# A change to a kernel

A Trainium2 kernel in raw Bass. Each change is traced through the code before it is run; then its result is given, and at the end why.

## The inputs

From the reference program:

~~~python
kernel_name = 'mk_conv_preact_d4_conv_nhwc64_99d737'
~~~

The reference program's inputs, by name, type and shape:

~~~text
x: float32 [4, 128, 64, 64]
L0_conv_W_in: float32 [256, 64]
L0_conv_conv_w: float32 [128, 4]
L0_conv_conv_b: float32 [128]
L0_conv_W_x: float32 [36, 128]
L0_conv_W_dt: float32 [128, 4]
L0_conv_b_dt: float32 [128]
L0_conv_A_log: float32 [128, 16]
L0_conv_Dp: float32 [128]
L0_conv_W_out: float32 [64, 128]
L1_conv_W_in: float32 [256, 64]
L1_conv_conv_w: float32 [128, 4]
L1_conv_conv_b: float32 [128]
L1_conv_W_x: float32 [36, 128]
L1_conv_W_dt: float32 [128, 4]
L1_conv_b_dt: float32 [128]
L1_conv_A_log: float32 [128, 16]
L1_conv_Dp: float32 [128]
L1_conv_W_out: float32 [64, 128]
L2_conv_conv_w: float32 [16, 128]
L2_conv_W1: float32 [3456, 3456]
L2_conv_b1: float32 [3456]
L2_conv_W2: float32 [3456, 3328]
L2_conv_b2: float32 [3328]
L2_conv_out_w: float32 [128, 13]
~~~

## The kernel

This version passes the check below. Parts that the changes do not touch are left out, as marked.

~~~python
import concourse.bass as bass
from concourse import mybir
from contextlib import ExitStack
fp32 = mybir.dt.float32
fp32r = mybir.dt.float32r
fp16 = mybir.dt.float16
bf16 = mybir.dt.bfloat16
ALU = mybir.AluOpType
ACT = mybir.ActivationFunctionType
AX = mybir.AxisListType
EXP_LN_TABLES = "natural_log_exp_and_others"
P = 128
B, T, N, F = 4, 128, 64, 64
PIX = N * F
G = F // 2
D = 128
S = 16
R = 4
TAPS = 4
BANK = 512
def wait(eng, sem, value):
    if isinstance(value, int) and value <= 0:
        return
    eng.wait_ge(sem, value)
# ... lines 25 to 137 left out
        self.rows = shared[0:1, 2 * N:2 * N + 4 * F].rearrange("p (k f) -> p k f", k=2)
# ... lines 139 to 197 left out
        at = j % B * G + g
# ... lines 199 to 278 left out
def prepare(nc, sem, ins, X, C, Ms, norm, s_x):
    with Memory(nc, "start") as m:
# ... lines 281 to 303 left out
        with nc.Block() as block:
# ... lines 305 to 312 left out
            def _(pool):
# ... lines 314 to 319 left out
                for part in range(2):
                    if part:
                        pool.wait_ge(s_done, part + 1)
                    nc.gpsimd.affine_select(out=rows, in_=rows, compare_op=ALU.not_equal, fill=1.0,
                                            base=-BLOCK * part, pattern=[[-1, S], [0, P]],
# ... lines 325 to 329 left out
            def _(act):
                col = lambda a: a.rearrange("(p o) -> p o", o=1)
                for i in range(2):
                    W = {k: ins[f"L{i}_conv_{k}"] for k in WEIGHTS}
# ... lines 334 to 350 left out
            def _(dve):
                def scale_taps(i):
                    twice = lambda a: a.unsqueeze(1).to_broadcast([P, 2, F])
                    dve.wait_ge(s_load[i], len(WEIGHTS) * 16)
                    for k in range(TAPS):
                        nc.vector.tensor_scalar(taps[i][:, TAPS - 1 - k, :, :], twice(w_in[i][:, 0, :]),
                                                cw[i][:, k:k + 1], None, ALU.mult).then_inc(s_taps[i], 1)
                    nc.vector.tensor_copy(taps[i][:, TAPS, :, :], twice(w_in[i][:, 1, :])).then_inc(s_taps[i], 1)
                    M = Ms[i]
                    nc.vector.tensor_scalar(M["diag_Dp"][:, :], C["ident"][:, :], dp[i][:, 0:1], None, ALU.mult)
                    dve.wait_ge(s_exp[i], 1)
                    nc.vector.tensor_scalar(M["A"][:, :], M["A"][:, :], -1.0, None, ALU.mult)
                def copy_turned(i):
                    M = Ms[i]
                    dve.wait_ge(s_turn[i], 5)
                    nc.vector.tensor_copy(wdt_t[i][:, :], turn_ps[i][0:R, dt_at:dt_at + D]).then_inc(s_wdt[i], 1)
                    nc.vector.tensor_copy(M["w_u"][:, :], tap_ps[i][:, 0:TAPS * D])
                    nc.vector.tensor_copy(M["w_z"][:, :], turn_ps[i][:, z_at:z_at + D])
                    for part in range(4):
                        c_from = x_at + R + part // 2 * S
                        nc.vector.tensor_copy(M["w_bc"][:, part * 2 * S:part * 2 * S + S],
                                              turn_ps[i][:, c_from:c_from + S])
                        nc.vector.tensor_copy(M["w_bc"][:, part * 2 * S + S:(part + 1) * 2 * S],
                                              turn_ps[i][:, x_at + R:x_at + R + S])
                    nc.vector.tensor_copy(M["w_out"][:, :], turn_ps[i][:, out_at:out_at + F])
                    dve.wait_ge(s_fused[i], 1)
                    nc.vector.tensor_copy(M["w_dt"][:, :], f_ps[i][:, 0:D])
                nc.vector.memset(C["one"][:, :], 1.0).then_inc(s_one, 1)
                dve.wait_ge(s_done, 1)
                scale_taps(0)
                dve.wait_ge(s_x[0], 16)
                norm.vector_stats(dve, 0)
                copy_turned(0)
                scale_taps(1)
                copy_turned(1)
                nc.vector.tensor_scalar(C["minus"][:, :], C["ident"][:, :], -1.0, None, ALU.mult)
                dve.wait_ge(s_done, 3)
                for i, unit in enumerate(DVE_UNITS):
                    nc.vector.tensor_copy(C["pick"][:, i * P:(i + 1) * P], pick[:, unit * P:(unit + 1) * P])
            @block.tensor
            def _(pe):
                ident = C["ident"]
                pe.wait_ge(s_done, 1)
                def turn(i):
                    pe.wait_ge(s_load[i], len(WEIGHTS) * 16)
                    pe.wait_ge(s_taps[i], TAPS + 1)
                    for k in range(TAPS):
                        last = nc.tensor.transpose(tap_ps[i][:, k * D:(k + 1) * D],
                                                   taps[i][:, k, :, :].rearrange("p c f -> p (c f)"), ident[:, :])
                    last.then_inc(s_turn[i], 1)
                    to = turn_ps[i]
                    nc.tensor.transpose(to[:, z_at:z_at + D], taps[i][:, TAPS, :, :].rearrange("p c f -> p (c f)"),
                                        ident[:, :]).then_inc(s_turn[i], 1)
                    nc.tensor.transpose(to[:, x_at:x_at + R + 2 * S], wx[i][:, :],
                                        ident[0:R + 2 * S, 0:R + 2 * S]).then_inc(s_turn[i], 1)
                    nc.tensor.transpose(to[0:R, dt_at:dt_at + D], wdt[i][:, :], ident[:, :]).then_inc(s_turn[i], 1)
                    nc.tensor.transpose(to[:, out_at:out_at + F], wout[i][:, :], ident[0:F, 0:F]).then_inc(s_turn[i], 1)
                def fuse(i):
                    pe.wait_ge(s_wdt[i], 1)
                    nc.tensor.matmul(f_ps[i][:, 0:D], wx[i][0:R, :], wdt_t[i][:, :], start=True,
                                     stop=True).then_inc(s_fused[i], 1)
                turn(0)
                pe.wait_ge(s_one, 1)
                norm.sum(pe, sum_ps[0], 0, 0)
                fuse(0)
                norm.sum(pe, sum_ps[1], 0, 1)
                turn(1)
                norm.sum(pe, sum_ps[0], 0, 2)
                fuse(1)
CHUNK_N = 8
PER_IMAGE = N // CHUNK_N
CHUNKS = B * PER_IMAGE
TOTAL = 2 * CHUNKS
LAST = TOTAL - 1
COLS = CHUNK_N * F
HALF = CHUNK_N // 2 * T
TOK = 2 * HALF
BLOCK = 2 * S
LAG = 3
PAIRS, DECAYS, STATES, C_ROWS = 2, 4, 4, 4
C_AT = 2 * BLOCK
GATE_AT, OUT_AT, ADD_AT = 2, 14, 15
C_WRITE_AT = 8
POOL_UNITS = (2, 4, 6, 8, 10)
DVE_UNITS = tuple(s for s in range(S) if s not in POOL_UNITS)
B_ROWS, DRIVE_AHEAD, B_LOAD_AHEAD = 5, 2, 2
NORM_AT = [None] + [5 * (j - 1) for j in range(1, B)] + [PER_IMAGE * (j - B + 2) + 1 for j in range(B, 2 * B)]
NORM_JOB = {first + phase: (j, phase) for j, first in enumerate(NORM_AT) if first is not None for phase in range(5)}
SECOND_STATS = {4: 1, 10: 2, 13: 3}
SUM_AT, SUMS = 14, {0: 0, 1: 1, 3: 2}
ACT_AT = ({}, {1: 0, 6: 1, 7: 2}, {1: 3, 2: 4, 6: 5, 13: 6}, {6: 7, 7: 8}, {1: 9})
POOL_AT = ({}, {3: 0, 10: 1}, {8: 2, 10: 3, 15: 4}, {1: 5}, {})
STAT_UNITS = (2, 6, 7, 10, 13, 14, 15, 16)
def stat_at(c, s):
    if s == 0:
        c, s = c - 1, S
    if s not in STAT_UNITS or c <= PER_IMAGE:
        return None
    j, slot = divmod((c - PER_IMAGE - 1) * len(STAT_UNITS) + STAT_UNITS.index(s), 2 * G)
    return (j + B, slot) if j < B else None
def mamba_layers(nc, sem, tag, X, C, Ms, norm, s_x):
    c_dram = nc.dram_tensor(f"{tag}_c_rows", (2, BLOCK, TOK), fp32, kind="Internal").ap()
    with Memory(nc, tag) as m:
        xt = m.sb("xt", [P, HALF])
        zero = m.sb("zero", [P, CHUNK_N])
        u = m.sb("u", [P, 2, TOK])
        dt = m.sb("dt", [P, 2, TOK])
        dtu = m.sb("dtu", [P, 2, TOK])
        sz = m.sb("sz", [P, 2, TOK])
        bc = m.sb("bc", [P, 2, TOK], fp32r)
        c_out = m.sb("c_out", [P, TOK])
        decay = m.sb("decay", [P, DECAYS, TOK])
        state = m.sb("state", [P, STATES, TOK])
        c_row = m.sb("c_row", [P, C_ROWS, TOK])
        b_row = m.sb("b_row", [P, B_ROWS, TOK])
        yz = m.sb("yz", [P, TOK])
        b_ps = [m.ps(f"b_ps{i}", [P, TOK]) for i in range(PAIRS)]
        y_ps = m.ps("y_ps", [P, TOK])
        prep_ps = m.ps("prep_ps", [P, TOK])
        spare_ps = prep_ps[:, BANK:TOK]
        s_turn = sem(f"{tag}_x_turned")
        s_edge = sem(f"{tag}_edges_cleared")
        s_xt = sem(f"{tag}_xt_ready")
        s_pu = sem(f"{tag}_u_product")
        s_u = sem(f"{tag}_u_ready")
        s_pbc = sem(f"{tag}_bc_product")
        s_rest = sem(f"{tag}_bc_rest")
        s_hi = sem(f"{tag}_bc_high")
        s_cc = sem(f"{tag}_c_copied")
        s_lo = sem(f"{tag}_bc_low")
        s_cw = sem(f"{tag}_c_written")
        s_pdt = sem(f"{tag}_dt_matmul")
        s_dt = sem(f"{tag}_dt_ready")
        s_dtu = sem(f"{tag}_dtu_ready")
        s_pz = sem(f"{tag}_z_product")
        s_sz = sem(f"{tag}_silu_z_ready")
        s_zero = sem(f"{tag}_starts_cleared")
        s_b = sem(f"{tag}_b_row")
        s_decay = sem(f"{tag}_decay_ready")
        s_drive = sem(f"{tag}_drive_ready")
        s_scan = sem(f"{tag}_state_ready")
        s_brow = [sem(f"{tag}_b_row_loaded_{i}") for i in range(B_ROWS)]
        s_start = sem(f"{tag}_start_cleared")
        s_bdrive = sem(f"{tag}_pool_drive_ready")
        s_crow = [sem(f"{tag}_c_row_loaded_{i}") for i in range(C_ROWS)]
        s_hc = sem(f"{tag}_hc_ready")
        s_y = sem(f"{tag}_y_summed")
        s_yz = sem(f"{tag}_yz_ready")
        s_out = sem(f"{tag}_out_product")
        s_add = sem(f"{tag}_x_updated")
        def weights(c):
            return Ms[c // CHUNKS]
        def columns(c):
            c %= CHUNKS
            return slice(c * COLS, (c + 1) * COLS)
        def half(h):
            return slice(h * HALF, (h + 1) * HALF)
        def by_dve(c, s):
            return c * len(DVE_UNITS) + sum(1 for k in DVE_UNITS if k <= s)
        def by_pool(c, s):
            return c * len(POOL_UNITS) + sum(1 for k in POOL_UNITS if k <= s)
        def b_slot(s):
            return POOL_UNITS.index(s)
        def rows(h):
            return slice(h * F, (h + 1) * F)
        def write_c(sp, n, par):
            wait(sp, s_cc, n + 1)
# ... lines 518 to 573 left out
        def pe_rows(pe, c, par, s):
# ... lines 575 to 577 left out
            if s in POOL_UNITS:
# ... lines 579 to 648 left out
        def act_unit(act, c, par, s):
# ... lines 650 to 657 left out
            if s in POOL_UNITS:
# ... lines 659 to 666 left out
        def dve_drive(dve, c, par, s):
            if s in POOL_UNITS:
# ... lines 669 to 674 left out
        def dve_scan(dve, c, par, s):
# ... lines 676 to 678 left out
            if s in POOL_UNITS:
# ... lines 680 to 691 left out
        def pool_prep(pool, n, par, k):
            if k == 13:
# ... lines 694 to 696 left out
                wait(pool, s_bdrive, len(POOL_UNITS) * (n - 1))
                nc.gpsimd.tensor_tensor(dtu[:, par, :], dt[:, par, :], u[:, par, :], ALU.mult).then_inc(s_dtu, 1)
        def pool_drive(pool, c, par, s):
            if s == POOL_UNITS[0]:
# ... lines 701 to 730 left out
        def behind(c, par, s, lag):
            if s >= lag:
                return c, par, s - lag
            return None if is_first(c) else (c - 1, 1 - par, S + s - lag)
        def sp_unit(sp, c, par, s, prep):
            load_c(sp, c, par, s)
            if s + B_LOAD_AHEAD in POOL_UNITS:
# ... lines 738 to 740 left out
        def pe_unit(pe, c, par, s, prep):
            pe_rows(pe, c, par, s)
            late = behind(c, par, s, LAG)
# ... lines 744 to 747 left out
            if s == OUT_AT and not is_first(c):
# ... lines 749 to 763 left out
        def pool_unit(pool, c, par, s, prep):
            late = behind(c, par, s, 1)
# ... lines 766 to 769 left out
            if s + DRIVE_AHEAD in POOL_UNITS:
# ... lines 771 to 776 left out
        with nc.Block() as block:
# ... lines 778 to 811 left out
            def _(pool):
                nc.gpsimd.memset(zero[:, :], 0.0).then_inc(s_edge, 1)
                for slot in range(DECAYS):
                    nc.gpsimd.memset(decay[:, slot, :].rearrange("p (q t) -> p q t", t=T)[:, :, 0:1],
# ... lines 816 to 826 left out
HID = TOP * P + L
# ... lines 828 to 836 left out
def top_blocks(nc, sem, tag, X, C, W, scale_g, bias_g):
    rec_dram = nc.dram_tensor(f"{tag}_rec", (3, 2, ROWS, WCOLS), bf16, kind="Internal").ap()
    with Memory(nc, tag) as m:
# ... lines 840 to 843 left out
        def slot(i):
# ... lines 845 to 849 left out
        def load_tile(sp, i):
# ... lines 851 to 854 left out
            sp.dma_start(slot(i)[:, 0:hi - lo], W[w][k * P:(k + 1) * P, lo:hi],
                         max_dma_last_dim=8192).then_inc(s_ring[i % (2 * WSLOTS)], 16)
        with Memory(nc, tag + "a") as a:
# ... lines 858 to 870 left out
            count = a.sb("count", [P, TOP])
# ... lines 872 to 915 left out
            with nc.Block() as block:
# ... lines 917 to 1059 left out
                def _(pe):
                    ident = C["ident"]
                    def turn(i):
                        wait(pe, s_flat, i + 1)
                        wait(pe, s_xtc, i - 1)
                        for part in range(4):
                            last = nc.tensor.transpose(xt_ps[i % 2][:, part * P:(part + 1) * P],
                                                       flat[:, i % FLAT, part * P:(part + 1) * P], ident[:, :])
# ... lines 1068 to 1112 left out
        with Memory(nc, tag + "b") as b_:
# ... lines 1114 to 1157 left out
            with nc.Block() as block:
                @block.sync
                def _(sp):
# ... lines 1161 to 1165 left out
                    for part, ready in ((0, s_high), (1, s_mid), (2, s_low)):
                        sp.wait_ge(ready, len(pieces(OUT)))
                        for c, width in ((0, WCOLS), (1, OUT - WCOLS)):
                            sp.dma_start(rec_dram[part, c, :, 0:width],
                                         rec[part][c * ROWS:(c + 1) * ROWS, 0:width]).then_inc(s_kept[part], 16)
                    load_grid(sp, 0)
                @block.tensor
                def _(pe):
                    def product(first, lhs, width):
# ... lines 1175 to 1182 left out
                        for k in range(KT):
# ... lines 1184 to 1186 left out
                            for i, c, at, n in spans:
                                last = nc.tensor.matmul(acc[i][lanes[c], 0:n], lhs(k),
                                                        slot(first + 2 * k + c)[:, i * BANK:i * BANK + n],
# ... lines 1190 to 1193 left out
                    ready = {j: max(x for x, (i, lo, hi, n) in enumerate(pieces(HID)) if i * BANK + lo < (j + 1) * P
                                    and i * BANK + hi > j * P) + 1 for j in range(16)}
                    for j in range(16):
                        pe.wait_ge(s_relu, ready[j])
# ... lines 1198 to 1319 left out
def small_attentions(nc, sem, tag, C, scales, kept):
# ... lines 1321 to 1334 left out
    with Memory(nc, tag) as m:
# ... lines 1336 to 1358 left out
        s_eh = sem(f"{tag}_exp_high")
# ... lines 1360 to 1362 left out
        s_pv = sem(f"{tag}_values_added")
# ... lines 1364 to 1390 left out
        def pe_scores(pe, r):
# ... lines 1392 to 1396 left out
            for kb in range(blocks[j]):
                step = scores_before[r] + kb
                keys = slice(kb * width[j], (kb + 1) * width[j])
# ... lines 1400 to 1404 left out
        def pe_values(pe, r):
            j, i = tiles[r]
            MT = images[j][1] // P
            wait(pe, s_one, 1)
            wait(pe, s_out, r - 1)
            wait_image(pe, j)
            wait(pe, s_et[r % DEPTH], 16 * (r // DEPTH + 1))
            for mt in range(MT):
                high = lambda stop: nc.tensor.matmul(o_ps[r % 2][:, 0:2 * P + 1], etl[:, r % DEPTH, mt, :],
                                                     vt[:, j % 2, mt, 0:2 * P + 1], start=(mt == 0), stop=stop)
                lows = lambda: nc.tensor.matmul(o_ps[r % 2][:, P:2 * P + 1], etl[:, r % DEPTH, MT + mt, :],
                                                vt[:, j % 2, mt, P:2 * P + 1], start=False, stop=False)
                if mt == MT - 1:
                    lows()
                    high(True).then_inc(s_pv, 1)
                else:
                    high(False)
                    lows()
# ... lines 1423 to 1426 left out
        def act_exp(act, r):
# ... lines 1428 to 1431 left out
            nc.scalar.activation(ehl[:, at, 0:n], scores, ACT.Exp, bias=shift[:, at:at + 1]).then_inc(s_eh, 1)
# ... lines 1433 to 1437 left out
        def pool_low(pool, r):
            n, at = images[tiles[r][0]][1], r % DEPTH
            wait(pool, s_eh, r + 1)
# ... lines 1441 to 1443 left out
        def dve_scores(dve, r):
            j = tiles[r][0]
            wait(dve, s_el, r - DEPTH + 1)
            for kb in range(blocks[j]):
                step = scores_before[r] + kb
                wait(dve, s_s, step + 1)
                nc.vector.tensor_scalar(s_sb[:, r % DEPTH, kb * width[j]:(kb + 1) * width[j]], s_ps[step % 4][:, 0:width[j]],
                                        0.0, None, ALU.add, ALU.max,
                                        accum_out=tile_max[:, r % DEPTH, kb:kb + 1]).then_inc(s_copy, 1)
# ... lines 1453 to 1460 left out
        def dve_inverse(dve, r):
            wait(dve, s_pv, r + 1)
            nc.vector.reciprocal(inv[:, r % 2:r % 2 + 1], o_ps[r % 2][:, 2 * P:2 * P + 1]).then_inc(s_inv, 1)
        def dve_out(dve, r):
            wait(dve, s_low, r + 1)
            wait(dve, s_ot, r - 1)
            nc.vector.scalar_tensor_tensor(out[:, r % 2, :], o_ps[r % 2][:, P:2 * P], inv[:, r % 2:r % 2 + 1], low[:, r % 2, :],
                                           ALU.mult, ALU.add).then_inc(s_out, 1)
# ... lines 1469 to 1487 left out
        with nc.Block() as block_:
            @block_.sync
            def _(sp):
# ... lines 1491 to 1494 left out
                for r in range(T_):
                    j, i = tiles[r]
                    n, at = images[j][1], r % DEPTH
                    if i == 0:
                        wait(sp, s_xl, blocks_before[j + 1])
                        wait(sp, s_pv, tiles_before[max(j - 1, 0)])
                        sp.dma_start_transpose(vt[:, j % 2, 0:n // P, 0:P], xl[:, j % IMAGES, 0:n]).then_inc(s_vt[j % 2], 16)
                        sp.dma_start_transpose(vt[:, j % 2, 0:n // P, P:2 * P], xh[:, j % IMAGES, 0:n]).then_inc(s_vt[j % 2], 16)
                    wait(sp, s_pv, r - DEPTH + 1)
                    wait(sp, s_eh, r + 1)
# ... lines 1505 to 1510 left out
            def _(pe):
                for r in range(T_ + TURN):
                    if tile_at(r):
                        pe_scores(pe, r)
                    if tile_at(r - VALUES):
                        pe_values(pe, r - VALUES)
# ... lines 1517 to 1527 left out
            def _(dve):
                nc.vector.memset(vt[:, :, :, 2 * P:2 * P + 1], 1.0).then_inc(s_one, 1)
                stage(dve, 0)
                for r in range(T_ + TURN):
                    if tile_at(r - NORMALISE):
                        dve_inverse(dve, r - NORMALISE)
# ... lines 1534 to 1536 left out
                    if tile_at(r - NORMALISE):
                        dve_out(dve, r - NORMALISE)
# ... lines 1539 to 1549 left out
def attention(nc, sem, tag, C, n, small, full, small_out):
    W = min(BANK, n)
    NB = n // W
    MT = n // P
    QT = n // P
    PARTS = min(2, NB)
    KEYS = n // PARTS
    PMT = KEYS // P
    EXPW = min(2 * BANK, KEYS)
    EXN = n // EXPW
    SLOTS = min(4, 2 * NB)
    G4 = MT // NB
    V = 2 * P + 16
    STAGE_AT = 4
    with Memory(nc, tag) as m:
        if full:
            X, scale_g, bias_g, kept, final = full
# ... lines 1567 to 1574 left out
        eh = m.sb("eh", [P, PARTS, KEYS], fp16)
        el = m.sb("el", [P, PARTS, KEYS], fp16)
        et = m.sb("et", [P, 2, 2 * PARTS, PMT, P], fp16)
        tile_max = m.sb("tile_max", [P, 2, NB])
# ... lines 1579 to 1586 left out
        if full:
# ... lines 1588 to 1595 left out
        s_vt = [sem(f"{tag}_values_turned{i}") for i in range(PARTS)]
# ... lines 1597 to 1600 left out
        s_eh = sem(f"{tag}_exp_high")
        s_e = sem(f"{tag}_exp_ready")
        s_el = sem(f"{tag}_exp_low")
        s_eht = [sem(f"{tag}_exp_high_turned{i}") for i in range(2 * PARTS)]
        s_elt = [sem(f"{tag}_exp_low_turned{i}") for i in range(2 * PARTS)]
        s_pv = sem(f"{tag}_values_added")
# ... lines 1607 to 1619 left out
        s_band = sem(f"{tag}_band_added")
        s_stored = sem(f"{tag}_group_stored")
        BLOCKS = n // W
        def stage(dve, b, blk, half):
            cols = slice(blk * W, (blk + 1) * W)
            count = b * BLOCKS + blk
            x = xn[:, :] if full else small[:, b, cols]
            if half == 1:
                if b >= 2:
                    wait(dve, s_s, (b - 1) * QT * NB)
                    for part in range(PARTS):
                        wait(dve, s_vt[part], 32 * (b - 1))
                if full:
                    dve.wait_ge(s_xn, count + 1)
                nc.vector.tensor_copy(xh[:, b % 2, cols], x).then_inc(s_xh, 1)
                dve.wait_ge(s_xh, count + 1)
                nc.vector.tensor_tensor(xl[:, b % 2, cols], x, xh[:, b % 2, cols], ALU.subtract).then_inc(s_xl, 1)
            elif full:
                rows = W // F
                src = X[:, b * PIX + blk * W:b * PIX + (blk + 1) * W].rearrange("p (h g e) -> p h g e", h=rows, e=2)
                dst = x.rearrange("p (h g e) -> p h g e", h=rows, e=2)
                per = lambda t: t[:, b * G:(b + 1) * G].unsqueeze(1).unsqueeze(3).to_broadcast([P, rows, G, 2])
                wait(dve, s_xl, count)
                nc.vector.tensor_tensor(dst, src, per(scale_g), ALU.mult).then_inc(s_mul, 1)
                dve.wait_ge(s_mul, count + 1)
                nc.vector.tensor_tensor(dst, dst, per(bias_g), ALU.add).then_inc(s_xn, 1)
        def turned(r, par):
            return 8 * (r - par) + 16
        def turned_before(r, par):
            return 8 * (r + par)
        def pe_scores(pe, b, i, par, kb):
            r = b * QT + i
            step = r * NB + kb
            if kb == 0:
                wait(pe, s_xl, (b + 1) * BLOCKS)
            wait(pe, s_copy, step + 1 - SLOTS)
            mine = bass.ds(i * P, P)
            keys = slice(kb * W, (kb + 1) * W)
            bank = s_ps[(par * NB + kb) % SLOTS][:, 0:W]
            nc.tensor.matmul(bank, xh[:, b % 2, mine], xh[:, b % 2, keys], start=True, stop=False)
            nc.tensor.matmul(bank, xh[:, b % 2, mine], xl[:, b % 2, keys], start=False, stop=False)
            nc.tensor.matmul(bank, xl[:, b % 2, mine], xh[:, b % 2, keys], start=False, stop=True).then_inc(s_s, 1)
        def pe_values(pe, b, i, par, kb):
            r = b * QT + i
            for mt in range(kb * G4, (kb + 1) * G4):
                part, j = mt // PMT, mt % PMT
                slot = par * PARTS + part
                if mt == 0:
                    wait(pe, s_out, r - 1)
                    wait(pe, s_one, 1)
                if j == 0:
                    wait(pe, s_vt[part], 32 * (b + 1))
                    wait(pe, s_eht[slot], turned(r, par))
                    wait(pe, s_elt[slot], turned(r, par))
                high = lambda stop: nc.tensor.matmul(o_ps[par][:, 0:2 * P + 1], et[:, 0, slot, j, :], vt[:, mt, 0:2 * P + 1],
                                                     start=(mt == 0), stop=stop)
                lows = lambda: nc.tensor.matmul(o_ps[par][:, P:2 * P + 1], et[:, 1, slot, j, :], vt[:, mt, P:2 * P + 1],
                                                start=False, stop=False)
                if mt == MT - 1:
                    lows()
                    last = high(True)
                else:
                    high(False)
                    last = lows()
                if j == PMT - 1:
                    last.then_inc(s_pv, 1)
        def pe_turn(pe, b, i, par):
            r = b * QT + i
            wait(pe, s_out, r + 1)
            wait(pe, s_x, r)
            nc.tensor.transpose(t_ps[:, 0:P], out[:, par, :], C["ident"][:, :]).then_inc(s_ot, 1)
        def act_exp(act, b, i, par, j):
            r = b * QT + i
            part, off = j * EXPW // KEYS, j * EXPW % KEYS
            if j == 0:
                wait(act, s_neg, r + 1)
            if off == 0 and not is_first(b, i, 0):
                wait(act, s_eht[(1 - par) * PARTS + part], turned_before(r, par))
            if not is_first(b, i, 0):
                wait(act, s_el, (r - 1) * EXN + j + 1)
            src = s_sb[:, par, j * EXPW:(j + 1) * EXPW]
            nc.scalar.activation(eh[:, part, off:off + EXPW], src, ACT.Exp, bias=shift[:, par:par + 1]).then_inc(s_eh, 1)
            nc.scalar.activation(src, src, ACT.Exp, bias=shift[:, par:par + 1]).then_inc(s_e, 1)
        def act_low(act, b, i, par):
            r = b * QT + i
            wait(act, s_inv, r + 1)
            wait(act, s_out, r - 1)
            nc.scalar.activation(low[:, par, :], o_ps[par][:, 0:P], ACT.Copy, scale=inv[:, par:par + 1]).then_inc(s_low, 1)
        def pool_low(pool, b, i, par, j):
            r = b * QT + i
            part, off = j * EXPW // KEYS, j * EXPW % KEYS
            wait(pool, s_eh, r * EXN + j + 1)
            wait(pool, s_e, r * EXN + j + 1)
            if off == 0 and not is_first(b, i, 0):
                wait(pool, s_elt[(1 - par) * PARTS + part], turned_before(r, par))
            nc.gpsimd.tensor_tensor(el[:, part, off:off + EXPW], s_sb[:, par, j * EXPW:(j + 1) * EXPW],
                                    eh[:, part, off:off + EXPW], ALU.subtract).then_inc(s_el, 1)
        def dve_scores(dve, b, i, par, kb):
            r = b * QT + i
            wait(dve, s_s, r * NB + kb + 1)
            if not is_first(b, i, 1):
                wait(dve, s_el, (r - 2) * EXN + kb * W // EXPW + 1)
            nc.vector.tensor_scalar(s_sb[:, par, kb * W:(kb + 1) * W], s_ps[(par * NB + kb) % SLOTS][:, 0:W], 0.0, None,
                                    ALU.add, ALU.max, accum_out=tile_max[:, par, kb:kb + 1]).then_inc(s_copy, 1)
        def dve_shift(dve, b, i, par):
            r = b * QT + i
            wait(dve, s_copy, (r + 1) * NB)
            wait(dve, s_neg, r)
            nc.vector.tensor_reduce(row_max[:, :], tile_max[:, par, :], axis=AX.X, op=ALU.max).then_inc(s_rmax, 1)
            wait(dve, s_rmax, r + 1)
            if not is_first(b, i, 1):
                wait(dve, s_e, (r - 1) * EXN)
            nc.vector.tensor_scalar(shift[:, par:par + 1], row_max[:, :], -1.0, SHIFT_UP, ALU.mult,
                                    ALU.add).then_inc(s_neg, 1)
        def dve_inverse(dve, b, i, par):
            r = b * QT + i
            wait(dve, s_pv, (r + 1) * PARTS)
            nc.vector.reciprocal(inv[:, par:par + 1], o_ps[par][:, 2 * P:2 * P + 1]).then_inc(s_inv, 1)
        def dve_out(dve, b, i, par):
            r = b * QT + i
            wait(dve, s_low, r + 1)
            wait(dve, s_ot, r - 1)
            nc.vector.scalar_tensor_tensor(out[:, par, :], o_ps[par][:, P:2 * P], inv[:, par:par + 1], low[:, par, :],
                                           ALU.mult, ALU.add).then_inc(s_out, 1)
        def dve_update(dve, b, i, par):
            r = b * QT + i
            wait(dve, s_ot, r + 1)
            if full:
                at = X[:, bass.ds(i * P + b * PIX, P)]
                nc.vector.tensor_tensor(at, at, t_ps[:, 0:P], ALU.add).then_inc(s_x, 1)
            else:
                w = {PIX // 4: N // 2, PIX // 16: N // 4}[n]
                rows = P // w
                to = small_out[:, b, bass.ds((i * rows + 1) * (w + 2) + 1, rows * (w + 2))]
                nc.vector.tensor_copy(to.rearrange("p (y x) -> p y x", x=w + 2)[:, :, 0:w],
                                      t_ps[:, 0:P].rearrange("p (y x) -> p y x", x=w)).then_inc(s_x, 1)
        def dve_band(dve, b, k, piece):
            g = b * (QT // 4) + k
            rows = X[:, bass.ds(k * 4 * P + b * PIX, 4 * P)]
            x2 = rows.rearrange("p (y x s) -> p y x s", x=N // 2, s=2)
            x4 = rows.rearrange("p (y x s) -> p y x s", x=N // 4, s=4)
            rows2, rows4 = (t.rearrange("p y s x -> p (y s) x") for t in (tall2, tall4))
            w2, w4 = N // 2, N // 4
            if piece == 0:
                wait(dve, s_small, 32 * g + 32)
                wait(dve, s_side2, 2 * g)
                wait(dve, s_band, 4 * g)
                for s in range(2):
                    nc.vector.tensor_scalar(tall2[:, :, s, :], small2[:, 2 * s:2 * s + 4, :], 0.25, None,
                                            ALU.mult).then_inc(s_part2, 1)
            if piece == 1:
                wait(dve, s_band, 4 * g)
                for s, share in enumerate((0.375, 0.125, 0.125, 0.375)):
                    at = s // 2 * 2
                    nc.vector.tensor_scalar(tall4[:, :, s, :], small4[:, at:at + 2, :], share, None,
                                            ALU.mult).then_inc(s_part4, 1)
            if piece == 2:
                wait(dve, s_part2, 2 * g + 2)
                for s in range(2):
                    nc.vector.scalar_tensor_tensor(tall2[:, :, s, :], small2[:, 1:5, :], 0.75, tall2[:, :, s, :],
                                                   ALU.mult, ALU.add).then_inc(s_tall2, 1)
            if piece == 3:
                wait(dve, s_part4, 4 * g + 4)
                for s, share in enumerate((0.625, 0.875, 0.875, 0.625)):
                    nc.vector.scalar_tensor_tensor(tall4[:, :, s, :], small4[:, 1:3, :], share, tall4[:, :, s, :],
                                                   ALU.mult, ALU.add).then_inc(s_tall4, 1)
            if piece == 4:
                wait(dve, s_tall2, 2 * g + 2)
                for s in range(2):
                    nc.vector.scalar_tensor_tensor(x2[:, :, :, s], rows2[:, :, 1:w2 + 1], 0.75, x2[:, :, :, s],
                                                   ALU.mult, ALU.add).then_inc(s_mid2, 1)
            if piece == 5:
                wait(dve, s_mid2, 2 * g + 2)
                for s in range(2):
                    nc.vector.scalar_tensor_tensor(x2[:, :, :, s], rows2[:, :, 2 * s:2 * s + w2], 0.25, x2[:, :, :, s],
                                                   ALU.mult, ALU.add).then_inc(s_side2, 1)
            if piece == 6:
                wait(dve, s_side2, 2 * g + 2)
                wait(dve, s_tall4, 4 * g + 4)
                for s, share in enumerate((0.625, 0.875, 0.875, 0.625)):
                    nc.vector.scalar_tensor_tensor(x4[:, :, :, s], rows4[:, :, 1:w4 + 1], share, x4[:, :, :, s],
                                                   ALU.mult, ALU.add).then_inc(s_mid4, 1)
            if piece == 7:
                wait(dve, s_mid4, 4 * g + 4)
                for s, share in enumerate((0.375, 0.125, 0.125, 0.375)):
                    at = s // 2 * 2
                    nc.vector.scalar_tensor_tensor(x4[:, :, :, s], rows4[:, :, at:at + w4], share, x4[:, :, :, s],
                                                   ALU.mult, ALU.add).then_inc(s_band, 1)
        PIECE_AT = {(0, 2): 0, (0, 4): 1, (0, 6): 2, (1, 1): 3, (1, 3): 4, (1, 6): 5, (2, 2): 6, (2, 5): 7}
        def is_first(b, i, upto):
            return isinstance(i, int) and b * QT + i <= upto
        def behind(b, i, par, lag):
            if not isinstance(i, int):
                return b, i - lag, (par + lag) % 2
            r = b * QT + i - lag
            return (r // QT, r % QT, r % 2) if 0 <= r < B * QT else None
        INVERSE_AT, OUT_AT, TURN_AT, UPDATE_AT = 0, min(1, NB - 1), min(2, NB - 1), min(4, NB - 1)
        def pe_slot(pe, b, i, par):
            now, values, done = (behind(b, i, par, k) for k in (0, 2, 3))
            for kb in range(NB):
                if now:
                    pe_scores(pe, *now, kb)
                if values:
                    pe_values(pe, *values, kb)
                if done and kb == TURN_AT:
                    pe_turn(pe, *done)
        def act_slot(act, b, i, par):
            exps, done = (behind(b, i, par, k) for k in (1, 3))
            for j in range(EXN):
                if exps:
                    act_exp(act, *exps, j)
                if done and j == 0:
                    act_low(act, *done)
        def pool_slot(pool, b, i, par):
            exps = behind(b, i, par, 1)
            for j in range(EXN):
                if exps:
                    pool_low(pool, *exps, j)
        def dve_slot(dve, b, i, par, j=0, k=0):
            now, done = (behind(b, i, par, k) for k in (0, 3))
            for kb in range(NB):
                if done and kb == INVERSE_AT:
                    dve_inverse(dve, *done)
                if now:
                    dve_scores(dve, *now, kb)
                if now and kb == NB - 1:
                    dve_shift(dve, *now)
                if done and kb == OUT_AT:
                    dve_out(dve, *done)
                if full and b < B and (j, kb) in PIECE_AT:
                    dve_band(dve, b, k, PIECE_AT[j, kb])
                if done and kb == UPDATE_AT:
                    if full and j == 3:
                        wait(dve, s_band, 4 * (b * (QT // 4) + k + 1))
                    dve_update(dve, *done)
            if b + 1 < B and (i - STAGE_AT) // 3 in range(BLOCKS) and (i - STAGE_AT) % 3 < 2:
                stage(dve, b + 1, (i - STAGE_AT) // 3, (i - STAGE_AT) % 3)
        def dve_slots(dve):
            for b in range(B):
                for i in range(QT):
                    dve_slot(dve, b, i, i % 2, i % 4, i // 4)
            for i in range(3):
                dve_slot(dve, B, i, i % 2, i, 0)
        def slots(eng, slot):
            for b in range(B):
                for i in range(QT):
                    slot(eng, b, i, i % 2)
            for i in range(3):
                slot(eng, B, i, i % 2)
        with nc.Block() as block_:
            @block_.sync
            def _(sp):
                def load_small(g):
                    wait(sp, s_tall2, 2 * g)
                    wait(sp, s_tall4, 4 * g)
                    b, k = divmod(g, QT // 4)
                    for tile, scale, rows in ((small2, 2, 4), (small4, 4, 2)):
                        w = N // scale + 2
                        sp.dma_start(tile[:, :, :], kept[scale][:, b, k * rows * w:(k + 1) * rows * w + 2 * w].rearrange(
                            "p (y x) -> p y x", x=w)).then_inc(s_small, 16)
                def store(g):
                    wait(sp, s_x, 4 * (g + 1))
                    wait(sp, s_band, 4 * (g + 1))
                    b, k = divmod(g, QT // 4)
                    cols = slice(k * 4 * P, (k + 1) * 4 * P)
                    sp.dma_start(final[b].rearrange("t n f -> t (n f)")[:, cols],
                                 X[:, b * PIX + k * 4 * P:b * PIX + (k + 1) * 4 * P]).then_inc(s_stored, 16)
                if full:
                    load_small(0)
                for b in range(B):
                    for i in range(QT):
                        if full and i % 4 == 1 and b * QT + i + 4 <= B * QT:
                            load_small((b * QT + i) // 4 + 1)
                        r, par = b * QT + i, i % 2
                        for part in range(PARTS):
                            slot = par * PARTS + part
                            ready = r * EXN + (part + 1) * EXN // PARTS
                            wait(sp, s_pv, (r - 2) * PARTS + part + 1)
                            wait(sp, s_eh, ready)
                            sp.dma_start_transpose(et[:, 0, slot, :, :], eh[:, part, :]).then_inc(s_eht[slot], 16)
                            wait(sp, s_el, ready)
                            sp.dma_start_transpose(et[:, 1, slot, :, :], el[:, part, :]).then_inc(s_elt[slot], 16)
                            if i == 0:
                                wait(sp, s_xl, (b + 1) * BLOCKS)
                                wait(sp, s_pv, (r - 1) * PARTS + part + 1)
                                tiles = slice(part * PMT, (part + 1) * PMT)
                                keys = slice(part * KEYS, (part + 1) * KEYS)
                                sp.dma_start_transpose(vt[:, tiles, 0:P], xl[:, b % 2, keys]).then_inc(s_vt[part], 16)
                                sp.dma_start_transpose(vt[:, tiles, P:2 * P], xh[:, b % 2, keys]).then_inc(s_vt[part], 16)
                        if full and r % 4 == 3 and r > 3:
                            store(r // 4 - 1)
                if full:
                    store(B * QT // 4 - 1)
                    sp.wait_ge(s_stored, 16 * (B * QT // 4))
            @block_.tensor
            def _(pe):
                slots(pe, pe_slot)
            @block_.scalar
            def _(act):
                act.preload_act_table_set(EXP_LN_TABLES)
                slots(act, act_slot)
            @block_.vector
            def _(dve):
                nc.vector.memset(vt[:, :, 2 * P:2 * P + 1], 1.0).then_inc(s_one, 1)
                for blk in range(BLOCKS):
                    stage(dve, 0, blk, 0)
                    stage(dve, 0, blk, 1)
                dve_slots(dve)
            @block_.gpsimd
            def _(pool):
                slots(pool, pool_slot)
def program(nc, ins, out):
    stack = ExitStack()
    with stack:
        def sem(name):
            return stack.enter_context(nc.semaphore(name))
        def sb(name, shape, dt=fp32):
            return stack.enter_context(nc.sbuf_tensor(name, shape, dt))
        X = sb("X", [P, B * PIX])
        C = {"ident": sb("ident", [P, P]), "one": sb("one", [P, P])}
        scale_g = sb("scale_g", [P, B * G])
        bias_g = sb("bias_g", [P, B * G])
        with Memory(nc, "mamba") as m:
            C["minus"] = m.sb("minus", [P, P], fp32r)
            C["pick"] = m.sb("pick", [P, len(DVE_UNITS) * P], fp32r)
            Ms = [{"w_u": m.sb(f"w_u{i}", [P, TAPS * D]), "w_z": m.sb(f"w_z{i}", [P, D]), "w_dt": m.sb(f"w_dt{i}", [P, D]),
                   "w_bc": m.sb(f"w_bc{i}", [P, 4 * BLOCK]), "w_out": m.sb(f"w_out{i}", [P, F]),
                   "diag_Dp": m.sb(f"diag_Dp{i}", [P, D]), "A": m.sb(f"A{i}", [P, S]),
                   "conv_b": m.sb(f"conv_b{i}", [P, 1]),
                   "b_dt": m.sb(f"b_dt{i}", [P, 1])} for i in range(2)]
            norm_c = m.sb("norm_c", [P, 2 * B, 2])
            with Semaphores(nc) as sem_m:
                s_x = [sem_m(f"x_loaded_{b}") for b in range(B)]
                norm = ImageNorm(nc, sem_m, m, X, C, scale_g, bias_g, norm_c)
                prepare(nc, sem_m, ins, X, C, Ms, norm, s_x)
                mamba_layers(nc, sem_m, "mamba", X, C, Ms, norm, s_x)
        top_blocks(nc, sem, "l2", X, C, {k: ins[f"L2_conv_{k}"] for k in
                   ("conv_w", "W1", "b1", "W2", "b2", "out_w")}, scale_g, bias_g)
        attend(nc, sem, "l3", X, C, scale_g, bias_g, out)
def kernel(**inputs):
    import numpy as np
    import concourse.bacc as bacc
    from concourse.bass_utils import run_bass_kernel_spmd
    nc = bacc.Bacc("TRN2", target_bir_lowering=False, num_devices=1)
    arrays, ins = {}, {}
    for name, a in inputs.items():
        a = np.ascontiguousarray(a)
        arrays[f"in_{name}"] = a
        ins[name] = nc.dram_tensor(f"in_{name}", a.shape, mybir.dt.from_np(a.dtype), kind="ExternalInput").ap()
    out = nc.dram_tensor("out", (B, T, N, F), fp32, kind="ExternalOutput").ap()
    program(nc, ins, out)
    return run_bass_kernel_spmd(nc, [arrays], core_ids=[0]).results[0]["out"]
~~~

## The check

Each version is built for the chip and then run in the instruction-level simulator with its race detector on. The run must end, and the outputs must be finite and agree with the reference within bounds. A version can fail by a data race, a semaphore race, a deadlock, NaN or inf, wrong values, a read of memory that it has not written, or a refusal by the build. The simulator fills memory that was never written with NaN and refuses most reads of bytes that still belong to an earlier tile. The race detector takes semaphore waits and drains, with what follows from them, as order. Queue order serves between TensorE's matmuls and transposes, except in the row-tile case below; on another engine it does not order a compute instruction's write after an earlier compute instruction's read, whatever the distance. It also counts as data races, when nothing orders them, two engines on one PSUM bank and 32-partition quadrant, reads included; two matmuls from different row tiles of one tiling mode into one bank and quadrant; and two Pool instructions in which different Q7 cores both read or both write the same 16 partitions, the cores being counted from each operand's start partition. A wait on an engine's compute instruction covers its earlier compute instructions. Most reads of SBUF or PSUM bytes last written under another tensor's name are refused, padding included.

## Change 1, to the kernel above

~~~diff
--- before.py
+++ after.py
@@ -1700,6 +1700,11 @@
             src = s_sb[:, par, j * EXPW:(j + 1) * EXPW]
             nc.scalar.activation(eh[:, part, off:off + EXPW], src, ACT.Exp, bias=shift[:, par:par + 1]).then_inc(s_eh, 1)
             nc.scalar.activation(src, src, ACT.Exp, bias=shift[:, par:par + 1]).then_inc(s_e, 1)
+            if off + EXPW == KEYS:
+                slot = par * PARTS + part
+                wait(act, s_pv, (r - 2) * PARTS + part + 1)
+                wait(act, s_eh, r * EXN + j + 1)
+                act.dma_start_transpose(et[:, 0, slot, :, :], eh[:, part, :]).then_inc(s_eht[slot], 16)
         def act_low(act, b, i, par):
             r = b * QT + i
             wait(act, s_inv, r + 1)
@@ -1895,8 +1900,6 @@
                             slot = par * PARTS + part
                             ready = r * EXN + (part + 1) * EXN // PARTS
                             wait(sp, s_pv, (r - 2) * PARTS + part + 1)
-                            wait(sp, s_eh, ready)
-                            sp.dma_start_transpose(et[:, 0, slot, :, :], eh[:, part, :]).then_inc(s_eht[slot], 16)
                             wait(sp, s_el, ready)
                             sp.dma_start_transpose(et[:, 1, slot, :, :], el[:, part, :]).then_inc(s_elt[slot], 16)
                             if i == 0:
~~~

### Trace

1. Hunk one, `act_exp`: after both activations of chunk j, when `off + EXPW == KEYS`, ACT waits on `s_pv` and `s_eh`, then transposes `eh[:, part, :]` into `et[:, 0, slot, :, :]`, adding 16 to `s_eht[slot]`. Hunk two, SP loop: the `s_eh` wait and the same high transpose leave. SP keeps the `s_pv` wait, the low transpose on `s_el`, and the `vt` transposes.

2. Is each transpose issued exactly once? For n=4096: W=512, NB=8, PARTS=2, KEYS=2048, PMT=16, EXPW=1024, EXN=4. Chunks give (part, off) = (0,0), (0,1024), (1,0), (1,1024), so issue happens at j=1 and j=3. For n=1024: KEYS=512, EXPW=512, EXN=2, so both j=0 and j=1 issue. That is one per part per tile in either case, last tile included.

3. Is the source complete? `wait(act, s_eh, r * EXN + j + 1)`: at r=0, j=1 it waits for 2; at r=5, j=3 it waits for 24; at r=127 (n=4096), j=3, it waits for 512. Each equals the old `ready` for that part, and the latest `eh` activation is the one that brings it. The DMA therefore reads finished bytes and does not rely on ACT queue order.

4. Is `et` free? Tile r writes slot `par*2+part`, last used by tile r-2. PE increments `s_pv` at `j == PMT - 1`, once per part. For r=2, part 0 the wait is for 1, and for part 1 it is for 2; r=127, part 1 needs 252. These cover exactly the matmuls reading that slot. At r=0 and 1 the threshold is nonpositive or belongs to no earlier reader; r=1, part 0 gives -1. Closed.

5. Is `eh` overwritten too early? The next tile's exp at `off == 0` waits on `s_eht[(1 - par) * PARTS + part]` at `turned_before`: r=1 gives 16, r=2 gives 16 on the odd slots, r=3 gives 32. At off=1024 the earlier wait on ACT already covers the whole part. Pool's read is covered by the `s_el` wait.

6. Can increments on `s_eht[slot]` mix? The second DMA on a slot belongs to r+2, and its issue waits for PE to finish that part of tile r, which itself needed `turned(r, par)`. ACT also met the r+1 wait earlier. Only ACT now feeds this semaphore, with multiples of 16, and these waits let no two be in flight on one slot.

7. Does ACT's new `s_pv` wait close a cycle? Tile r's exps run in ACT slot r+1. Tile r-2's values run in PE slot r and need its transposes, issued during ACT slot r-1, plus `s_out >= r-3`, whose latest `act_low(r-4)` ran in ACT slot r-1. In PE slot r, `pe_turn` of r-3 needs `act_low(r-3)`, from ACT slot r, also earlier. DVE's slot r needs `s_e` and `s_el` only through r-2.

8. At n=1024 the j=0 wait would precede `act_low(r-2)`. PE values of r-2 do not need that low; they only need outputs through r-4. At the drain, `behind` still gives tile 127 in slot 128, and its transposes are consumed by PE in slot 129. No cycle closes.

9. What did the removed SP wait protect? The low DMA waits `s_el` at the same `ready`; Pool waited on both `s_eh` and `s_e` before those products. The `vt` writes have their own `s_xl` and `s_pv` waits. `load_small` and `store` have their own waits, so no access loses its order.

10. Legality: `eh` and `et` are fp16 SBUF, 128 partitions, shapes unchanged. The Trainium skill's DMA page allows the plain transpose from ACT as HWDGE.

11. Can transposes from two queues overlap? The high DMA of part 1 on ACT and the low DMA of part 0 on SP have no mutual wait. The DMA page warns that such streams silently corrupt both destinations on silicon. The bytes here are disjoint (`et[:, 0]` against `et[:, 1]` or `vt`), so the stated detector's same-memory rule does not catch them. Whether the simulator enforces the crossbar restriction is not shown.

12. Forecast: semaphore counts, buffer reuse and progress all close. The riskiest new access is ACT's write of `et[:, 0, slot]`, closed by `wait(act, s_pv, (r - 2) * PARTS + part + 1)`. The unserialised transpose streams are a real hardware hazard and the remaining doubt, but the listed check does not name them; a pass is more likely.

Verdict before the run: it passes the check (chance of passing: 69 in 100).

### Result

The version failed with a data race.

~~~text
RaceCondition: Serialization hazard (transpose DMA then transpose DMA): the earlier instruction completes at semaphore $163 >= 16 and engine SP has only waited for $163 >= 0 when the current instruction issues; two descriptor streams (different issuing engines or SWDGE queues) may have crossbar transposes in flight at the same time. On trn2 both complete with status ok while whole source rows can land in the wrong columns of both destinations. Make that engine wait for the value the earlier instruction completes at, its full completion count: a smaller count, or waiting only until the earlier instruction has issued, is not enough.
Earlier instruction:
I-46452 : ACT DmaTransposeAnt wait:S[l3s1_exp_high]>=2 out=[dt.float16@l3s1_et_set:[[16384, 128], [128, 16], [1, 128]]] in=[dt.float16@l3s1_eh_set:[[4096, 128], [1, 2048]]] tile_src_rows=16 tile_src_cols=128  update:S[l3s1_exp_high_turned0]+=16
Current instruction:
I-31610 :  SP DmaTransposeAnt wait:S[l3s1_exp_low]>=2 out=[dt.float16@l3s1_et_set+8192:[[16384, 128], [128, 16], [1, 128]]] in=[dt.float16@l3s1_el_set:[[4096, 128], [1, 2048]]] tile_src_rows=16 tile_src_cols=128  update:S[l3s1_exp_low_turned0]+=16
~~~

## Trying a fix

Step 11 found it: ACT's I-46452 completes at 16 on $163, `s_eht[0]`, while SP issues I-31610 having waited only for 0. A repair that keeps both streams must order them both ways: SP waits for each high transpose, ACT for the preceding low and `vt` transposes.

~~~diff
--- before.py
+++ after.py
@@ -1705,4 +1705,6 @@
                 wait(act, s_pv, (r - 2) * PARTS + part + 1)
                 wait(act, s_eh, r * EXN + j + 1)
+                wait(act, s_elt[slot - 1], turned(r, par) if part else turned_before(r, par))
+                wait(act, s_vt[part - 1], 32 * (b + (part > 0 or i > 0)))
                 act.dma_start_transpose(et[:, 0, slot, :, :], eh[:, part, :]).then_inc(s_eht[slot], 16)
         def act_low(act, b, i, par):
@@ -1902,4 +1904,5 @@
                             wait(sp, s_pv, (r - 2) * PARTS + part + 1)
                             wait(sp, s_el, ready)
+                            wait(sp, s_eht[slot], turned(r, par))
                             sp.dma_start_transpose(et[:, 1, slot, :, :], el[:, part, :]).then_inc(s_elt[slot], 16)
                             if i == 0:
~~~

The transposes form one chain: high, low, any `vt` pair, then the next high, each handover on a full count. Index `slot - 1` wraps to the last part of tile r-1. The new risk is a cycle when ACT awaits `vt` part 0 at i=0: it needs PE values of r-1 in slot r+1, which need only earlier exponentials and `act_low`, already issued. Left-out transposes in neighbouring blocks remain the doubt; a pass is likely. Chance of passing: 85 in 100.

The patched version passed the check.

The run confirms that the patched version passes the simulator's check; it was not run on a chip. The patch cures the fault and keeps the high transposes on ACT. It gives up any overlap of transposes on the two queues, and ACT's later work now waits behind SP's low and `vt` transposes. The forecast's "need only earlier exponentials" is too narrow: those values also need the scores' copies and r-1's high and low transposes.

## Why change 1 failed

The rule is in the message and in the Trainium skill's DMA page: crossbar transposes from two descriptor streams may not be in flight together, even on disjoint bytes, and the later stream must wait for the earlier one's full completion count. Before the change, SP issued all the printed transposes of `attention`, in one stream. On silicon the results could be wrong too: the page records silent corruption of both destinations, measured on trn2.

The trace in hindsight. Step 11 found the hazard and left open whether the simulator enforces the restriction. Step 12 went wrong in its forecast: it expected a pass because "the listed check does not name them". The message's pair is nearer than step 11's example: part 0 of the same tile on both queues. The code showed it: SP's low transpose waited on `s_pv` and `s_el` only, and no printed SP line of `attention` waited on `s_eht`.

Step 9's "no access loses its order" holds for the buffers only: moving the high transposes took away the order that the single SP stream gave. Step 8 mixes cases: for n=1024, QT is 8 and the last of the 4*8 tiles is 31, so tile 127 belongs to n=4096. The counts in steps 3 to 5 hold, but they order only the buffers. The patched version adds the missing order between the two streams, in both directions.

To carry over. When a change moves a `dma_start_transpose` to another issuing engine, check every two transposes of different streams that could be in flight together: the later one must be issued after a wait, its own or one that it follows from, for the earlier one's full completion count, even if no bytes are shared. Gathers with transpose issued from GpSimd count as such streams too. Treat the documented crossbar corruption as a fault, not as a doubt that the buffer waits settle.
